# Routed expert rows regrouped so that every tile shares one per-block routing-weight expansion; row table shrunk and the mixer's term slots moved into the arena

A Trainium2 kernel in raw Bass, reviewed for correctness before it was run.

## The reference

~~~python
import numpy as np
import jax
import jax.numpy as jnp
def _softmax(x, axis=-1):
    return jax.nn.softmax(x, axis=axis)
def _gelu(x):
    return jax.nn.gelu(x, approximate=True)
def _silu(x):
    return jax.nn.silu(x)
def _sigmoid(x):
    return jax.nn.sigmoid(x)
def _layernorm(x, axis=-1, eps=1e-05):
    m = jnp.mean(x, axis=axis, keepdims=True)
    v = jnp.var(x, axis=axis, keepdims=True)
    return (x - m) / jnp.sqrt(v + eps)
def _scatter_add(tgt, idx, src, axis=0):
    return tgt.at[idx].add(src)
def _segment_sum(src, seg, n):
    return jax.ops.segment_sum(src, seg, n)
kernel_name = 'mk_macaron_d1_jaxref_r8_7ffc76'
def setup_inputs(seed: int=0):
    np.random.seed(seed)
    _w = jnp.asarray
    def _L0_attn_setup():
        import jax, jax.numpy as jnp
        import numpy as np
        B, L, R = (4, 256, 128)
        HID, EXP, K = (64, 2, 3)
        D = HID * EXP
        N = HID
        key = jax.random.key(seed)
        ks = jax.random.split(key, 16)
        g = lambda k, s: jax.random.normal(k, s, dtype=jnp.float32) * 0.02
        inp = {'up_x': jax.random.normal(ks[0], (B, L, R), dtype=jnp.float32), 'W_up': g(ks[1], (R, 2 * D)), 'b_up': g(ks[2], (2 * D,)), 'conv_w': g(ks[3], (D, K)), 'conv_b': g(ks[4], (D,)), 'W_delta': g(ks[5], (D, D)), 'b_delta': g(ks[6], (D,)), 'W_B': g(ks[7], (D, N)), 'b_B': g(ks[8], (N,)), 'W_C': g(ks[9], (D, N)), 'b_C': g(ks[10], (N,)), 'A_log': jnp.log(jnp.broadcast_to(jnp.arange(1, N + 1, dtype=jnp.float32), (D, N))), 'D_skip': jnp.ones((D,), dtype=jnp.float32), 'W_down': g(ks[11], (D, R)), 'b_down': g(ks[12], (R,))}
        return inp
    _L0_attn_in = _L0_attn_setup()
    def _L0_ffn_setup():
        import jax, jax.numpy as jnp
        import numpy as np
        H = 128
        I = 88
        E = 64
        TOP_K = 8
        NG = 8
        TOPK_GROUP = 4
        N_SHARED = 2
        ROUTED_SCALE = 2.5
        S_I = I * N_SHARED
        def _route(x, gate_w, gate_bias):
            T = x.shape[0]
            logits = x @ gate_w.T
            scores = jax.nn.sigmoid(logits)
            scores_for_choice = scores + gate_bias[None, :]
            grp = scores_for_choice.reshape(T, NG, E // NG)
            group_scores = jnp.sum(jax.lax.top_k(grp, 2)[0], axis=-1)
            _, gidx = jax.lax.top_k(group_scores, TOPK_GROUP)
            gmask = jnp.zeros((T, NG), dtype=scores.dtype).at[jnp.arange(T)[:, None], gidx].set(1.0)
            emask = jnp.repeat(gmask, E // NG, axis=1)
            masked = jnp.where(emask > 0, scores_for_choice, 0.0)
            _, topk_idx = jax.lax.top_k(masked, TOP_K)
            topk_w = jnp.take_along_axis(scores, topk_idx, axis=1)
            topk_w = topk_w / (jnp.sum(topk_w, axis=-1, keepdims=True) + 1e-20)
            topk_w = topk_w * ROUTED_SCALE
            rw = jnp.zeros((T, E), dtype=scores.dtype).at[jnp.arange(T)[:, None], topk_idx].add(topk_w)
            return rw
        def _mlp(x, gw, uw, dw):
            return jax.nn.silu(x @ gw.T) * (x @ uw.T) @ dw.T
        key = jax.random.key(seed)
        ks = jax.random.split(key, 10)
        sc = 0.02
        return {'hidden_states': jax.random.normal(ks[0], (1, 128, H), dtype=jnp.float32), 'gate_w': sc * jax.random.normal(ks[1], (E, H), dtype=jnp.float32), 'gate_bias': sc * jax.random.normal(ks[2], (E,), dtype=jnp.float32), 'Wg': sc * jax.random.normal(ks[3], (E, I, H), dtype=jnp.float32), 'Wu': sc * jax.random.normal(ks[4], (E, I, H), dtype=jnp.float32), 'Wd': sc * jax.random.normal(ks[5], (E, H, I), dtype=jnp.float32), 'Sg': sc * jax.random.normal(ks[6], (S_I, H), dtype=jnp.float32), 'Su': sc * jax.random.normal(ks[7], (S_I, H), dtype=jnp.float32), 'Sd': sc * jax.random.normal(ks[8], (H, S_I), dtype=jnp.float32)}
    _L0_ffn_in = _L0_ffn_setup()
    _d = {'L0_attn_up_x': _L0_attn_in['up_x'], 'L0_attn_W_up': _L0_attn_in['W_up'], 'L0_attn_b_up': _L0_attn_in['b_up'], 'L0_attn_conv_w': _L0_attn_in['conv_w'], 'L0_attn_conv_b': _L0_attn_in['conv_b'], 'L0_attn_W_delta': _L0_attn_in['W_delta'], 'L0_attn_b_delta': _L0_attn_in['b_delta'], 'L0_attn_W_B': _L0_attn_in['W_B'], 'L0_attn_b_B': _L0_attn_in['b_B'], 'L0_attn_W_C': _L0_attn_in['W_C'], 'L0_attn_b_C': _L0_attn_in['b_C'], 'L0_attn_A_log': _L0_attn_in['A_log'], 'L0_attn_D_skip': _L0_attn_in['D_skip'], 'L0_attn_W_down': _L0_attn_in['W_down'], 'L0_attn_b_down': _L0_attn_in['b_down'], 'L0_ffn_gate_w': _L0_ffn_in['gate_w'], 'L0_ffn_gate_bias': _L0_ffn_in['gate_bias'], 'L0_ffn_Wg': _L0_ffn_in['Wg'], 'L0_ffn_Wu': _L0_ffn_in['Wu'], 'L0_ffn_Wd': _L0_ffn_in['Wd'], 'L0_ffn_Sg': _L0_ffn_in['Sg'], 'L0_ffn_Su': _L0_ffn_in['Su'], 'L0_ffn_Sd': _L0_ffn_in['Sd']}
    _x0 = _d['L0_attn_up_x']
    _d['L0_attn_up_x'] = jax.random.normal(jax.random.fold_in(jax.random.key(seed), 1), (4, 1024, 128), dtype=_x0.dtype)
    del _x0
    return _d
def reference(L0_attn_up_x, L0_attn_W_up, L0_attn_b_up, L0_attn_conv_w, L0_attn_conv_b, L0_attn_W_delta, L0_attn_b_delta, L0_attn_W_B, L0_attn_b_B, L0_attn_W_C, L0_attn_b_C, L0_attn_A_log, L0_attn_D_skip, L0_attn_W_down, L0_attn_b_down, L0_ffn_gate_w, L0_ffn_gate_bias, L0_ffn_Wg, L0_ffn_Wu, L0_ffn_Wd, L0_ffn_Sg, L0_ffn_Su, L0_ffn_Sd):
    def _L0_attn_ref(up_x, W_up, b_up, conv_w, conv_b, W_delta, b_delta, W_B, b_B, W_C, b_C, A_log, D_skip, W_down, b_down):
        import jax, jax.numpy as jnp
        import numpy as np
        B, L, R = (4, 256, 128)
        HID, EXP, K = (64, 2, 3)
        D = HID * EXP
        N = HID
        Lq = up_x.shape[1]
        u = up_x @ W_up + b_up
        left, right = jnp.split(u, 2, axis=-1)
        xp = jnp.pad(left, ((0, 0), (K - 1, 0), (0, 0)))
        conv = sum((conv_w[:, k] * xp[:, k:k + Lq, :] for k in range(K))) + conv_b
        x = jax.nn.silu(conv)
        delta = jax.nn.softplus(x @ W_delta + b_delta)
        Bm = x @ W_B + b_B
        Cm = x @ W_C + b_C
        A = -jnp.exp(A_log)
        dA = jnp.exp(delta[..., None] * A)
        dBx = delta[..., None] * Bm[:, :, None, :] * x[..., None]
        def step(h, inputs):
            dA_t, dBx_t, C_t = inputs
            h = dA_t * h + dBx_t
            y_t = jnp.einsum('bdn,bn->bd', h, C_t)
            return (h, y_t)
        h0 = jnp.zeros((up_x.shape[0], D, N), dtype=x.dtype)
        _, ys = jax.lax.scan(step, h0, (jnp.swapaxes(dA, 0, 1), jnp.swapaxes(dBx, 0, 1), jnp.swapaxes(Cm, 0, 1)))
        y = jnp.swapaxes(ys, 0, 1) + D_skip * x
        gated = y * jax.nn.silu(right)
        return gated @ W_down + b_down
    def _L0_ffn_ref(hidden_states, gate_w, gate_bias, Wg, Wu, Wd, Sg, Su, Sd):
        import jax, jax.numpy as jnp
        import numpy as np
        H = 128
        I = 88
        E = 64
        TOP_K = 8
        NG = 8
        TOPK_GROUP = 4
        N_SHARED = 2
        ROUTED_SCALE = 2.5
        S_I = I * N_SHARED
        def _route(x, gate_w, gate_bias):
            T = x.shape[0]
            logits = x @ gate_w.T
            scores = jax.nn.sigmoid(logits)
            scores_for_choice = scores + gate_bias[None, :]
            grp = scores_for_choice.reshape(T, NG, E // NG)
            group_scores = jnp.sum(jax.lax.top_k(grp, 2)[0], axis=-1)
            _, gidx = jax.lax.top_k(group_scores, TOPK_GROUP)
            gmask = jnp.zeros((T, NG), dtype=scores.dtype).at[jnp.arange(T)[:, None], gidx].set(1.0)
            emask = jnp.repeat(gmask, E // NG, axis=1)
            masked = jnp.where(emask > 0, scores_for_choice, 0.0)
            _, topk_idx = jax.lax.top_k(masked, TOP_K)
            topk_w = jnp.take_along_axis(scores, topk_idx, axis=1)
            topk_w = topk_w / (jnp.sum(topk_w, axis=-1, keepdims=True) + 1e-20)
            topk_w = topk_w * ROUTED_SCALE
            rw = jnp.zeros((T, E), dtype=scores.dtype).at[jnp.arange(T)[:, None], topk_idx].add(topk_w)
            return rw
        def _mlp(x, gw, uw, dw):
            return jax.nn.silu(x @ gw.T) * (x @ uw.T) @ dw.T
        B, S, _ = hidden_states.shape
        x = hidden_states.reshape(B * S, H)
        rw = _route(x, gate_w, gate_bias)
        expert_out = jax.vmap(lambda gw_, uw_, dw_: _mlp(x, gw_, uw_, dw_))(Wg, Wu, Wd)
        routed = jnp.einsum('eth,te->th', expert_out, rw)
        shared = _mlp(x, Sg, Su, Sd)
        out = (routed + shared).reshape(B, S, H)
        return out
    x = L0_attn_up_x
    x = x + 0.5 * _L0_ffn_ref(_layernorm(x, axis=-1), L0_ffn_gate_w, L0_ffn_gate_bias, L0_ffn_Wg, L0_ffn_Wu, L0_ffn_Wd, L0_ffn_Sg, L0_ffn_Su, L0_ffn_Sd)
    x = x + _L0_attn_ref(_layernorm(x, axis=-1), L0_attn_W_up, L0_attn_b_up, L0_attn_conv_w, L0_attn_conv_b, L0_attn_W_delta, L0_attn_b_delta, L0_attn_W_B, L0_attn_b_B, L0_attn_W_C, L0_attn_b_C, L0_attn_A_log, L0_attn_D_skip, L0_attn_W_down, L0_attn_b_down)
    x = x + 0.5 * _L0_ffn_ref(_layernorm(x, axis=-1), L0_ffn_gate_w, L0_ffn_gate_bias, L0_ffn_Wg, L0_ffn_Wu, L0_ffn_Wd, L0_ffn_Sg, L0_ffn_Su, L0_ffn_Sd)
    return x
_drawn_inputs = setup_inputs
def setup_inputs(seed=0):
    import zlib
    import numpy as np
    out = dict(_drawn_inputs(seed))
    spreads = {'L0_attn_D_skip': (1.0, 0.6)}
    factors = {'L0_attn_W_up': 8.0,
     'L0_attn_b_up': 8.0,
     'L0_attn_conv_w': 8.0,
     'L0_attn_conv_b': 8.0,
     'L0_attn_W_delta': 8.0,
     'L0_attn_b_delta': 8.0,
     'L0_attn_W_B': 8.0,
     'L0_attn_b_B': 8.0,
     'L0_attn_W_C': 8.0,
     'L0_attn_b_C': 8.0,
     'L0_attn_A_log': 8.0,
     'L0_attn_W_down': 8.0,
     'L0_attn_b_down': 3.052,
     'L0_ffn_gate_w': 8.0,
     'L0_ffn_gate_bias': 8.0,
     'L0_ffn_Wg': 8.0,
     'L0_ffn_Wu': 8.0,
     'L0_ffn_Wd': 8.0,
     'L0_ffn_Sg': 8.0,
     'L0_ffn_Su': 8.0,
     'L0_ffn_Sd': 8.0}
    for name, (base, spread) in spreads.items():
        noise = np.random.default_rng([zlib.crc32(name.encode()), seed]).standard_normal(out[name].shape)
        drawn = base * np.exp(spread * noise) if base else spread * noise
        out[name] = jnp.asarray(drawn.astype(out[name].dtype))
    for name, factor in factors.items():
        out[name] = (out[name] * factor).astype(out[name].dtype)
    return out
~~~

## The kernel before

This version passed the check below.

Parts that the change does not touch are left out, as marked.

~~~python
from contextlib import ExitStack
import concourse.bass as bass
from concourse import mybir
F32 = mybir.dt.float32
F16 = mybir.dt.float16
ALU = mybir.AluOpType
ACT = mybir.ActivationFunctionType
AX_X = mybir.AxisListType.X
ds = bass.ds
P = 128
BATCH, SEQ = 4, 1024
TOKENS = BATCH * SEQ
BLK = 512
NBLK = TOKENS // BLK
HALVES = SEQ // BLK
SUB = BLK // P
HSLOTS = 4
HLAG = 3
PREP = 20
MAGIC = 0x5F3759DF
NEWTON = 3
SLOTS = 4
YLAG = 3
STATE = 64
TAPS = 3
EXPERTS, INNER, SHARED = 64, 88, 176
GROUPS, KEEP_GROUPS, TOPK = 8, 4, 8
PER_GROUP = EXPERTS // GROUPS
ROUTED_ROWS = EXPERTS * INNER
ROWS = ROUTED_ROWS + SHARED
ROUTED_TILES = ROUTED_ROWS // P
TILES = -(-ROWS // P)
LAST = ROWS - (TILES - 1) * P
ROUTED_SCALE = 2.5
EPS = 1e-5
WS = 64.0
PAD = 1e30
GONE = -1e30
GPAD = GROUPS + KEEP_GROUPS
V_UPL, V_UPR, V_TAP, V_CONV, V_DELTA, V_B, V_C, V_SKIP, V_DOWN = 0, 1, 2, 5, 6, 7, 8, 9, 10
NVEC = 11
def macaron(nc, x_in, w_up, w_delta, w_b2, w_c2, w_down, vecs_in, a_log, gate_wt, gate_bias,
            wg_in, wu_in, wd_in, wd_last, row_of_expert_in, one_hot_in, eye_in, eye16_in, out):
    ctx = ExitStack()
    with ctx:
        def sb(name, shape, dt=F32):
            return ctx.enter_context(nc.sbuf_tensor(name, shape, dt))
        def sem(name):
            return ctx.enter_context(nc.semaphore(name))
        x = sb("x", [P, TOKENS])
        wg = [sb(f"wg_{k}", [P, TILES * P], F16) for k in ("high", "low")]
        wu = [sb(f"wu_{k}", [P, TILES * P], F16) for k in ("high", "low")]
        wd = [sb(f"wd_{k}", [P, TILES * P], F16) for k in ("high", "low")]
        row_of_expert = sb("row_of_expert", [P, ROUTED_ROWS], F16)
        F1 = sb("F1", [P, TOKENS])
        F2 = sb("F2", [P, BATCH * (SEQ + TAPS - 1)])
        F3 = sb("F3", [P, TOKENS])
        F4 = sb("F4", [P, TOKENS])
        xh = F1[:, :].bitcast(F16)
        rwt = F2[:, :].bitcast(F16)
        delta = F1
        left, dx = F2, F2
        normed, conv_x = F3, F3
        gate = F4
        bs = sb("b_halves", [P, TOKENS], F16)
        cs = sb("c_halves", [P, TOKENS], F16)
        arena = sb("arena", [P, 6 * SEQ])
        silu_g = [arena[:, k * BLK:(k + 1) * BLK] for k in range(2)]
        prod = [arena[:, (2 + k) * BLK:(3 + k) * BLK] for k in range(2)]
        hid = [arena[:, (4 + k) * BLK:(5 + k) * BLK] for k in range(2)]
        halves = arena[:, 6 * BLK:(6 + HSLOTS + TILES - ROUTED_TILES) * BLK].bitcast(F16)
        hid_hi = [halves[:, 2 * k * BLK:(2 * k + 1) * BLK] for k in range(HSLOTS + TILES - ROUTED_TILES)]
        hid_lo = [halves[:, (2 * k + 1) * BLK:(2 * k + 2) * BLK] for k in range(HSLOTS + TILES - ROUTED_TILES)]
        decay = [arena[:, k * SEQ:(k + 1) * SEQ] for k in range(2)]
        state = [arena[:, (2 + k) * SEQ:(3 + k) * SEQ] for k in range(2)]
        table = row_of_expert[:, :].bitcast(F32)
        term = [arena[:, (4 + k) * SEQ:(5 + k) * SEQ] for k in range(2)] \
            + [table[:, k * SEQ:(k + 1) * SEQ] for k in range(2)]
        w_up_sb = sb("w_up_sb", [P, 2 * P])
        w_delta_sb = sb("w_delta_sb", [P, P])
        w_b_sb = sb("w_b_sb", [P, P])
        w_c_sb = sb("w_c_sb", [P, P])
        w_down_sb = sb("w_down_sb", [P, P])
        vecs = sb("vecs", [P, NVEC])
        a_neg = sb("a_neg", [P, STATE])
        gate_w_sb = sb("gate_w_sb", [P, EXPERTS])
        gate_b_sb = sb("gate_b_sb", [P, EXPERTS])
        one_hot = sb("one_hot", [P, STATE], F16)
        eye = sb("eye", [P, P])
        eye16 = sb("eye16", [P, P], F16)
        mean_w = sb("mean_w", [P, P])
        NE = SUB * EXPERTS
        NG = SUB * GROUPS
# ... lines 94 to 98 left out
        mn, ml = [bf[:, (5 * NE + k * NG * 2):(5 * NE + (k + 1) * NG * 2)] for k in range(2)]
        rwp = bs[:, 12 * NE:14 * NE].rearrange("p (t e) -> p t e", t=SUB)
        top8 = sb("top8", [P, 2, SUB, 8])
        gscore = sb("gscore", [P, SUB, GPAD])
        gleft = sb("gleft", [P, SUB, GPAD])
        gmask = sb("gmask", [P, NG])
        denom = sb("denom", [P, SUB])
        nt = NBLK * SUB
        var_t, tmp_t, rstd_t = [sb(f"rstd_{k}", [P, nt]) for k in range(3)]
        bank = ctx.enter_context(nc.psum_tensor("bank", [P, 8, BLK], F32))
        s_x = sem("x_loaded")
        s_small = sem("small_loaded")
        s_row = sem("row_table_loaded")
        s_stage = [sem(f"stage_loaded{k}") for k in range(4)]
        s_split = sem("weights_split")
        s_const = sem("constants_set")
        s_aneg = sem("a_neg_ready")
        s_out = sem("out_stored")
        s_mean, s_cent, s_sq, s_var, s_rstd, s_rstd_ps, s_xn = map(sem, (
            "mean_ready", "centred", "squared", "var_ready", "rstd_ready", "rstd_spread", "normed"))
        m_mean, m_cent, m_sq, m_var, m_newton, m_rstd, m_rstd_ps, m_norm = map(sem, (
            "m_mean_ready", "m_centred", "m_squared", "m_var_ready", "m_newton_chain", "m_rstd_ready",
            "m_rstd_spread", "m_normed"))
        s_xhi, s_xlo = sem("x_high"), sem("x_low")
        s_logit, s_expo, s_rwp, s_rwt_ps, s_rwt = map(sem, (
            "logits_ready", "exp_ready", "routing_ready", "routing_transposed", "routing_stored"))
        s_vec = sem("vector_chain")
        s_g, s_u, s_rw, s_silu, s_prod, s_hid, s_hhi, s_hlo, s_dn, s_xadd = map(sem, (
            "gate_rows", "up_rows", "weight_rows", "silu_ready", "product_ready", "hidden_ready",
# ... lines 128 to 141 left out
        CREDIT = {s_cent: 1, s_silu: 2, s_prod: 2, s_hid: 2, s_hlo: 2, s_dn: HSLOTS, s_xadd: 1, s_xlo: 1,
                  s_lsb: 2, s_gate: 2, s_rel: 2, s_bl: 4, s_dl: 1, s_scan: 2, s_crow: 1, s_term: 2,
                  s_yacc: SLOTS, s_skip: 1, s_xmix: 2, s_x1: 1, s_vec: 1, m_cent: 2, m_var: 2, m_norm: 2}
        def done(s, i):
            return CREDIT[s] + i + 1
        chunks = []
# ... lines 148 to 153 left out
            buf, at = stage_of[c % 4]
            return buf[0:chunks[c][4], at:at + chunks[c][2]]
        AT_MEAN, AT_CENT, AT_SQUARE, AT_VAR, AT_NEWTON, AT_SPREAD, AT_NORM, AT_LOGITS, AT_TANH, AT_ROUTE = \
            0, 1, 1, 2, 3, 6, 7, 8, 8, 9
        block = ctx.enter_context(nc.Block())
        @block.sync
        def _(sp):
            for k in range(4):
                w = TOKENS // 4
                sp.dma_start(x[:, k * w:(k + 1) * w], x_in[:, k * w:(k + 1) * w]).then_inc(s_x, 16)
            for dst, src in ((gate_w_sb, gate_wt), (gate_b_sb, gate_bias), (eye16, eye16_in), (vecs, vecs_in),
                             (a_neg, a_log), (w_up_sb, w_up), (w_delta_sb, w_delta), (w_b_sb, w_b2),
                             (w_c_sb, w_c2), (w_down_sb, w_down), (one_hot, one_hot_in), (eye, eye_in)):
                sp.dma_start(dst[:, :], src).then_inc(s_small, 16)
            for c, (w, at, n, src, rows) in enumerate(chunks):
                if c >= 4:
                    sp.wait_ge(s_split, c - 4 + 1)
                sp.dma_start(stage(c), src).then_inc(s_stage[c % 4], 16)
                if c == 3:
                    sp.dma_start(row_of_expert[:, :], row_of_expert_in).then_inc(s_row, 16)
            sp.wait_ge(s_yacc, done(s_yacc, BATCH * STATE - 1))
            sp.dma_start(row_of_expert[:, :], row_of_expert_in).then_inc(s_row, 16)
            with sp.Fori(0, NBLK) as blk:
                sp.wait_ge(s_xadd, done(s_xadd, NBLK + blk))
                sp.dma_start(out[:, ds(blk * BLK, BLK)], x[:, ds(blk * BLK, BLK)]).then_inc(s_out, 16)
            sp.wait_ge(s_out, 16 * NBLK)
        SMALL = 16 * 12
        NCONST = 8
        @block.tensor
        def _(pe):
            for s in (s_dn, s_yacc, m_var):
                pe.sem_inc(s, CREDIT[s])
            def mm(dst, lhsT, rhs, start=True, stop=True):
                return pe.matmul(dst, lhsT, rhs, start=start, stop=stop)
            def column_of_rstd(t):
                return rstd_t[:, t:t + 1].broadcast_to([P, P])
            def prepare(place, blk, r):
                if place == AT_MEAN:
                    mm(bank[:, 7, :], mean_w[:, :], x[:, ds(blk * BLK, BLK)]).then_inc(s_mean, 1)
                if place == AT_VAR:
                    pe.wait_ge(s_sq, r + 1)
# ... lines 195 to 197 left out
                if place == AT_SPREAD:
                    pe.wait_ge(s_rstd, r + 1)
                    for t in range(SUB):
                        i = mm(bank[:, 7, t * P:(t + 1) * P], column_of_rstd(t), eye[:, :])
                    i.then_inc(s_rstd_ps, 1)
                if place == AT_LOGITS:
                    pe.wait_ge(s_xn, r + 1)
                    for t in range(SUB):
                        i = mm(bank[:, 7, t * EXPERTS:(t + 1) * EXPERTS], xn[:, t * P:(t + 1) * P], gate_w_sb[:, :])
                    i.then_inc(s_logit, 1)
                if place == PREP:
                    pe.wait_ge(s_rwp, r + 1)
                    dst = bank[:, 7, 0:BLK // 2].bitcast(F16)
                    for t in range(SUB):
                        i = pe.transpose(dst[:, t * P:(t + 1) * P], rwp[:, t, :], eye16[:, :])
                    i.then_inc(s_rwt_ps, 1)
            def rows(blk, j, u, k, routed=True):
                hi, lo = xh[:, ds(blk * BLK, BLK)], xh[:, ds(blk * BLK + TOKENS, BLK)]
                def product(dst, w):
                    wh, wl = w[0][:, ds(j * P, P)], w[1][:, ds(j * P, P)]
                    mm(dst, wh, hi, True, False)
                    mm(dst, wh, lo, False, False)
                    return mm(dst, wl, hi, False, True)
                pe.wait_ge(s_silu, u + 1)
                product(bank[:, k, :], wg).then_inc(s_g, 1)
                pe.wait_ge(s_prod, u + 1)
                product(bank[:, 2 + k, :], wu).then_inc(s_u, 1)
                pe.wait_ge(s_hid, u + 1)
                if routed:
                    mm(bank[:, 4 + k, :], row_of_expert[:, ds(j * P, P)], rwt[:, ds(blk * BLK, BLK)])\
                        .then_inc(s_rw, 1)
            def down(j, u, slot, start=False, stop=False):
                pe.wait_ge(s_hlo, done(s_hlo, u))
                wh, wl = wd[0][:, ds(j * P, P)], wd[1][:, ds(j * P, P)]
                mm(bank[:, 6, :], wh, hid_hi[slot], start, False)
                mm(bank[:, 6, :], wh, hid_lo[slot], False, False)
                mm(bank[:, 6, :], wl, hid_hi[slot], False, stop).then_inc(s_dn, 1)
            def ffn(layer):
                for place in range(PREP + 1):
                    prepare(place, 0, layer * NBLK)
                if layer == 0:
                    pe.wait_ge(s_split, len(chunks))
                pe.wait_ge(s_row, 16 * (layer + 1))
                base = layer * NBLK * TILES
                def tiles(blk, last=False):
                    u = base + blk * TILES
                    def step(q, j, k, start=False, routed=True):
                        rows(blk, q + j, u + q + j, j % 2, routed)
                        d = q + j - HLAG
                        if start:
                            pe.wait_ge(s_xadd, layer * NBLK + blk + 1)
                        down(d, u + d, (k - HLAG) % HSLOTS, start=start)
                    step(0, HLAG, HLAG, start=True)
                    for place in range(PREP):
                        step(0, HSLOTS + place, place)
                        if not last:
                            prepare(place, blk + 1, layer * NBLK + blk + 1)
                    with pe.Fori(1 + PREP // HSLOTS, ROUTED_TILES // HSLOTS) as q:
                        for k in range(HSLOTS):
                            step(HSLOTS * q, k, k)
                    if not last:
                        prepare(PREP, blk + 1, layer * NBLK + blk + 1)
                    for j in range(ROUTED_TILES, TILES):
                        step(0, j, j, routed=False)
                    for k in range(HLAG):
                        if not last:
                            if k == 0:
                                pe.wait_ge(s_rwt, layer * NBLK + blk + 2)
                                pe.wait_ge(s_xlo, done(s_xlo, layer * NBLK + blk + 1))
                            rows(blk + 1, k, u + TILES + k, k % 2)
                        j = TILES - HLAG + k
                        down(j, u + j, j % HSLOTS if j < ROUTED_TILES else HSLOTS + j - ROUTED_TILES,
                             stop=(k == HLAG - 1))
                pe.wait_ge(s_rwt, layer * NBLK + 1)
                pe.wait_ge(s_xlo, done(s_xlo, layer * NBLK))
                for k in range(HLAG):
                    rows(0, k, base + k, k % 2)
                with pe.Fori(0, NBLK - 1) as blk:
                    tiles(blk)
                tiles(NBLK - 1, last=True)
            def mixer():
                def variance(n, k):
                    pe.wait_ge(m_sq, n + 1)
                    for t in range(SUB):
                        i = mm(bank[:, 2, ds(n * SUB + t, 1)], sqs[k][:, t * P:(t + 1) * P], mean_w[:, 0:1])
                    i.then_inc(m_var, 1)
                for k in range(2):
                    mm(bank[:, k, :], mean_w[:, :], x[:, k * BLK:(k + 1) * BLK]).then_inc(m_mean, 1)
                with pe.Fori(0, NBLK // 2 - 1) as n:
                    for k in range(2):
                        variance(2 * n + k, k)
                        pe.wait_ge(m_cent, 2 * n + k + 3)
                        mm(bank[:, k, :], mean_w[:, :], x[:, ds((2 * n + k + 2) * BLK, BLK)]).then_inc(m_mean, 1)
                for k in range(2):
                    variance(NBLK - 2 + k, k)
                pe.wait_ge(m_rstd, 1)
                for n in range(NBLK):
# ... lines 295 to 297 left out
                    i.then_inc(m_rstd_ps, 1)
                pe.wait_ge(m_norm, done(m_norm, NBLK - 1))
                with pe.Fori(0, BATCH) as b:
                    for h in range(HALVES):
                        n = b * HALVES + h
                        src = normed[:, ds(b * SEQ + h * BLK, BLK)]
                        pe.wait_ge(s_lsb, n + 1)
                        mm(bank[:, h, :], w_up_sb[:, 0:P], src).then_inc(s_l, 1)
                        pe.wait_ge(s_gate, n + 1)
                        mm(bank[:, 2 + h, :], w_up_sb[:, P:2 * P], src).then_inc(s_r, 1)
                pe.wait_ge(s_lsb, done(s_lsb, NBLK - 1))
                pe.wait_ge(s_gate, done(s_gate, NBLK - 1))
                with pe.Fori(0, BATCH) as b:
                    for h in range(HALVES):
                        n = b * HALVES + h
                        src = conv_x[:, ds(b * SEQ + h * BLK, BLK)]
                        pe.wait_ge(s_x1, done(s_x1, b))
                        pe.wait_ge(s_rel, n + 1)
                        mm(bank[:, h, :], w_delta_sb[:, :], src).then_inc(s_zd, 1)
                        pe.wait_ge(s_bl, 2 * n + 1)
                        mm(bank[:, 2 + h, :], w_b_sb[:, :], src).then_inc(s_zb, 1)
                        pe.wait_ge(s_bl, 2 * n + 2)
                        mm(bank[:, 4 + h, :], w_c_sb[:, :], src).then_inc(s_zc, 1)
                pe.wait_ge(s_bl, done(s_bl, 2 * NBLK - 1))
                pe.wait_ge(s_rel, done(s_rel, NBLK - 1))
                def pair(b, n, adds):
                    halves = [(h, *add) for add in adds for h in range(HALVES)]
                    def add_half():
# ... lines 326 to 328 left out
                        if h == 0:
                            if start:
                                pe.wait_ge(s_skip, b + 1)
                            pe.wait_ge(s_term, done(s_term, base + j))
                        i = mm(bank[:, 6 + h, :], eye[:, :], term[j % SLOTS][:, h * BLK:(h + 1) * BLK], start, stop)
                        if h == HALVES - 1:
                            i.then_inc(s_yacc, 1)
                    if n is None:
                        while halves:
                            add_half()
                        return
                    for stack, first, freed, ready in ((bs, 0, s_scan, s_bps), (cs, 4, s_crow, s_cps)):
                        for k in range(2):
                            at = n[0] + n[1] + k
                            sel = one_hot[:, ds(at, 1)].broadcast_to([P, P])
                            pe.wait_ge(freed, b * STATE + at + 1)
                            for h in range(HALVES):
                                to = first + h + (2 * k if stack is bs else 0)
                                i = mm(bank[:, to, :], sel, stack[:, ds(b * SEQ + h * BLK, BLK)])
                            i.then_inc(ready, 1)
                            for _ in range({(0, 0): 1, (0, 1): 0, (4, 0): 2, (4, 1): 1}[first, k]):
                                add_half()
                def states(b, first=False):
                    u = b * STATE
                    over = [] if first else [(u - STATE, STATE - YLAG + k, False, k == YLAG - 1) for k in range(YLAG)]
# ... lines 354 to 362 left out
                with pe.Fori(0, BATCH) as b:
                    for h in range(HALVES):
                        pe.wait_ge(s_gated, b + 1)
                        pe.wait_ge(s_xmix, b * HALVES + h + 1)
                        mm(bank[:, h, :], w_down_sb[:, :], gate[:, ds(b * SEQ + h * BLK, BLK)]).then_inc(s_mix, 1)
            pe.wait_ge(s_x, 64)
            pe.wait_ge(s_small, SMALL)
            pe.wait_ge(s_const, NCONST)
            ffn(0)
# ... lines 372 to 376 left out
        def _(act):
            for s in (s_silu, s_lsb, s_gate, s_rel, s_crow, s_x1):
                act.sem_inc(s, CREDIT[s])
            def prepare(place, blk, r):
# ... lines 381 to 388 left out
                if place == PREP:
                    act.wait_ge(s_rwt_ps, r + 1)
                    act.activation(rwt[:, ds(blk * BLK, BLK)], bank[:, 7, 0:BLK // 2].bitcast(F16), ACT.Copy)\
                        .then_inc(s_rwt, 1)
            def silu(u, k):
                act.wait_ge(s_g, u + 1)
                act.wait_ge(s_prod, u + 1)
                act.activation(silu_g[k], bank[:, k, :], ACT.Silu, scale=1.0 / WS).then_inc(s_silu, 1)
            def high(u, k, slot):
                act.wait_ge(s_hid, done(s_hid, u))
                act.wait_ge(s_dn, u + 1)
                act.activation(hid_hi[slot], hid[k], ACT.Copy).then_inc(s_hhi, 1)
            def ffn(layer):
                act.preload_act_table_set("silu_and_others")
                for place in range(PREP + 1):
                    prepare(place, 0, layer * NBLK)
                if layer == 0:
                    for c, (w, at, n, src, rows) in enumerate(chunks):
                        act.wait_ge(s_stage[c % 4], 16 * (c // 4 + 1))
                        act.activation(w[0][0:rows, at:at + n], stage(c), ACT.Copy, scale=WS).then_inc(s_whi, 1)
                base = layer * NBLK * TILES
                def tiles(blk, last=False):
                    u = base + blk * TILES
                    for j in range(HSLOTS + PREP):
# ... lines 413 to 430 left out
            def mixer():
                with act.Fori(0, NBLK // 2) as n:
                    for k in range(2):
                        act.wait_ge(m_cent, done(m_cent, 2 * n + k))
                        act.wait_ge(m_var, 2 * n + k + 1)
                        act.activation(sqs[k], normed[:, ds((2 * n + k) * BLK, BLK)], ACT.Square).then_inc(m_sq, 1)
# ... lines 437 to 474 left out
                with act.Fori(0, BATCH) as b:
                    with act.Fori(0, STATE // SLOTS) as q:
                        for k0 in range(0, SLOTS, 2):
                            for k in (k0, k0 + 1):
                                act.wait_ge(s_scan, b * STATE + SLOTS * q + k + 1)
                                act.activation(decay[k % 2], delta[:, ds(b * SEQ, SEQ)], ACT.Exp,
                                               scale=a_neg[:, ds(SLOTS * q + k, 1)]).then_inc(s_dec, 1)
                            for k in (k0, k0 + 1):
                                u = b * STATE + SLOTS * q + k
                                act.wait_ge(s_cps, u + 1)
                                act.wait_ge(s_yacc, u + 1)
                                act.activation(term[k].rearrange("p (h t) -> p h t", h=HALVES), bank[:, 4:6, :],
                                               ACT.Copy).then_inc(s_crow, 1)
            act.wait_ge(s_small, SMALL)
            act.wait_ge(s_const, NCONST)
            ffn(0)
# ... lines 491 to 493 left out
        def _(dve):
# ... lines 495 to 506 left out
            NEWTON_STEPS = 3 + 3 * NEWTON
            ROUTE_STEPS = 27
            CHAIN = NEWTON_STEPS + ROUTE_STEPS
            def prepare(place, blk, r):
# ... lines 511 to 513 left out
                if place == AT_NORM:
                    dve.wait_ge(s_rstd_ps, r + 1)
                    dve.wait_ge(s_xlo, r + 1)
                    dve.tensor_tensor(xn, cent, bank[:, 7, :], ALU.mult).then_inc(s_xn, 1)
                for first, count, at, places in ((0, NEWTON_STEPS, AT_NEWTON, AT_SPREAD - AT_NEWTON),
                                                 (NEWTON_STEPS, ROUTE_STEPS, AT_ROUTE, PREP - AT_ROUTE)):
# ... lines 520 to 523 left out
            def chain(r, lo, hi):
                n = [0]
                def chained(make, bare=False):
                    if lo <= n[0] < hi:
                        dve.wait_ge(s_vec, r * CHAIN + n[0] + 1)
# ... lines 529 to 571 left out
                tt(rest, rest, choice, ALU.not_equal)
                tt(score, score, rest, ALU.mult)
                chained(lambda: dve.tensor_reduce(denom[:, :], s3, AX_X, ALU.add))
                chained(lambda: dve.tensor_scalar(denom[:, :], denom[:, :], 1e-20, 1.0 / (ROUTED_SCALE * WS),
                                                  ALU.add, ALU.mult))
                chained(lambda: dve.reciprocal(denom[:, :], denom[:, :]))
                tt(s3, s3, denom[:, :].unsqueeze(2).broadcast_to([P, SUB, EXPERTS]), ALU.mult)
                chained(lambda: dve.tensor_copy(rwp[:, :, 0:EXPERTS], s3))
                tt(rwp[:, :, EXPERTS:], s3, rwp[:, :, 0:EXPERTS], ALU.subtract)
                assert n[0] == CHAIN, n[0]
                for last, ready in ((NEWTON_STEPS, s_rstd), (CHAIN, s_rwp)):
                    if lo < last <= hi:
                        dve.wait_ge(s_vec, r * CHAIN + last + 1)
                        dve.sem_inc(ready, 1)
            def hidden(u, k, rw=None):
                dve.wait_ge(s_silu, done(s_silu, u))
                dve.wait_ge(s_u, u + 1)
                dve.scalar_tensor_tensor(prod[k], bank[:, 2 + k, :], 1.0 / WS, silu_g[k], ALU.mult, ALU.mult)\
                    .then_inc(s_prod, 1)
                dve.wait_ge(s_prod, done(s_prod, u))
                dve.wait_ge(s_hlo, u + 1)
                if rw is not None:
                    dve.wait_ge(s_rw, rw + 1)
                    dve.tensor_tensor(hid[k], prod[k], bank[:, 4 + k, :], ALU.mult).then_inc(s_hid, 1)
                else:
                    dve.tensor_scalar(hid[k], prod[k], WS, None, ALU.mult).then_inc(s_hid, 1)
            def ffn(layer):
                for place in range(PREP + 1):
                    prepare(place, 0, layer * NBLK)
                if layer == 0:
                    for c, (w, at, n, src, rows) in enumerate(chunks):
                        dve.wait_ge(s_whi, c + 1)
                        dve.scalar_tensor_tensor(w[1][0:rows, at:at + n], stage(c), WS, w[0][0:rows, at:at + n],
                                                 ALU.mult, ALU.subtract).then_inc(s_split, 1)
                base, rbase = layer * NBLK * TILES, layer * NBLK * ROUTED_TILES
                def tiles(blk, last=False):
                    u, r = base + blk * TILES, rbase + blk * ROUTED_TILES
                    for j in range(HLAG, HSLOTS + PREP):
                        hidden(u + j, j % 2, r + j)
                        if not last and j >= HSLOTS:
                            prepare(j - HSLOTS, blk + 1, layer * NBLK + blk + 1)
                    with dve.Fori((HSLOTS + PREP) // 2, ROUTED_TILES // 2) as q:
                        for k in range(2):
                            hidden(u + 2 * q + k, k, r + 2 * q + k)
                    for j in range(ROUTED_TILES, TILES):
                        hidden(u + j, j % 2)
                    if not last:
                        for k in range(HLAG):
                            hidden(u + TILES + k, k % 2, r + ROUTED_TILES + k)
                    dve.wait_ge(s_dn, done(s_dn, u + TILES - 1))
                    xb = x[:, ds(blk * BLK, BLK)]
                    dve.scalar_tensor_tensor(xb, bank[:, 6, :], 0.5 / (WS * WS), xb, ALU.mult, ALU.add)\
                        .then_inc(s_xadd, 1)
                for k in range(HLAG):
                    hidden(base + k, k % 2, rbase + k)
                with dve.Fori(0, NBLK - 1) as blk:
                    tiles(blk)
                tiles(NBLK - 1, last=True)
            def mixer():
                lp = left[:, :].rearrange("p (b t) -> p b t", b=BATCH)
                dve.memset(lp[:, :, 0:TAPS - 1], 0.0).then_inc(s_pad, 1)
                with dve.Fori(0, NBLK // 2) as n:
                    for k in range(2):
                        at = ds((2 * n + k) * BLK, BLK)
                        dve.wait_ge(m_mean, 2 * n + k + 1)
                        dve.tensor_tensor(normed[:, at], x[:, at], bank[:, k, :], ALU.subtract).then_inc(m_cent, 1)
                count = [0]
                def chained(make):
                    make().then_inc(m_newton, 1)
                    count[0] += 1
                    dve.wait_ge(m_newton, count[0])
                dve.wait_ge(m_var, done(m_var, NBLK - 1))
                newton(chained, bank[:, 2, 0:NBLK * SUB], NBLK * SUB)
                dve.sem_inc(m_rstd, 1)
                for n in range(NBLK):
                    at = slice(n * BLK, (n + 1) * BLK)
                    dve.wait_ge(m_rstd_ps, n + 1)
                    dve.tensor_tensor(normed[:, at], normed[:, at], bank[:, 4 + n % 2, :], ALU.mult).then_inc(m_norm, 1)
                dve.wait_ge(s_pad, 1)
                with dve.Fori(0, BATCH) as b:
                    tap = [left[:, ds(b * (SEQ + TAPS - 1) + k, SEQ)] for k in range(TAPS)]
                    w = [vecs[:, V_TAP + k:V_TAP + k + 1] for k in range(TAPS)]
                    dve.wait_ge(s_lsb, done(s_lsb, b * HALVES + HALVES - 1))
                    dve.tensor_scalar(term[0], tap[0], w[0], None, ALU.mult).then_inc(s_taps, 1)
                    dve.wait_ge(s_taps, 2 * b + 1)
                    dve.scalar_tensor_tensor(term[1], tap[1], w[1], term[0], ALU.mult, ALU.add).then_inc(s_taps, 1)
                    dve.wait_ge(s_taps, 2 * b + 2)
                    dve.wait_ge(s_x1, b + 1)
                    dve.scalar_tensor_tensor(state[0], tap[2], w[2], term[1], ALU.mult, ALU.add).then_inc(s_conv, 1)
                dve.wait_ge(s_aneg, 1)
                dve.tensor_scalar(a_neg[:, :], a_neg[:, :], -1.0, None, ALU.mult).then_inc(s_aneg, 1)
                with dve.Fori(0, BATCH) as b:
                    for h in range(HALVES):
                        n = b * HALVES + h
                        at = b * SEQ + h * BLK
                        dve.wait_ge(s_rel, done(s_rel, n))
                        dve.tensor_tensor(delta[:, ds(at, BLK)], decay[0][:, 0:BLK], decay[1][:, 0:BLK], ALU.add)\
                            .then_inc(s_dl, 1)
                        dve.wait_ge(s_dl, done(s_dl, n))
                        dve.tensor_tensor(dx[:, ds(at, BLK)], delta[:, ds(at, BLK)], conv_x[:, ds(at, BLK)], ALU.mult)\
                            .then_inc(s_dxs, 1)
# ... lines 673 to 681 left out
                def pair(b, n):
                    for k in range(2):
                        dbx = bank[:, 2 * k:2 * k + 2, :]
                        dve.wait_ge(s_bps, b * STATE + n + k + 1)
                        dve.tensor_tensor(dbx, dbx, split(dx[:, ds(b * SEQ, SEQ)]), ALU.mult).then_inc(s_dbx, 1)
                    for k in range(2):
                        u = b * STATE + n + k
# ... lines 689 to 691 left out
                        dve.tensor_tensor_scan(state[k], decay[k],
                                               bank[:, 2 * k:2 * k + 2, :].rearrange("p h t -> p (h t)"),
                                               0.0, ALU.mult, ALU.add).then_inc(s_scan, 1)
                def finish(b):
                    at = b * SEQ
                    dve.wait_ge(s_yacc, done(s_yacc, b * STATE + STATE - 1))
                    dve.scalar_tensor_tensor(split(delta[:, ds(at, SEQ)]), split(conv_x[:, ds(at, SEQ)]),
                                             vecs[:, V_SKIP:V_SKIP + 1], bank[:, 6:8, :], ALU.mult, ALU.add)\
                        .then_inc(s_skip, 1)
                    dve.wait_ge(s_skip, done(s_skip, b))
                    dve.tensor_tensor(gate[:, ds(at, SEQ)], gate[:, ds(at, SEQ)], delta[:, ds(at, SEQ)], ALU.mult)\
                        .then_inc(s_gated, 1)
                def states(b, first=False):
                    pair(b, 0)
                    if not first:
# ... lines 707 to 720 left out
            dve.wait_ge(s_x, 64)
            dve.wait_ge(s_small, SMALL)
            dve.wait_ge(s_const, NCONST)
            ffn(0)
# ... lines 725 to 727 left out
        def _(pool):
# ... lines 729 to 735 left out
            for w in wd:
                pool.memset(w[:, (TILES - 1) * P:], 0.0).then_inc(s_const, 1)
            def ffn(layer):
                def prepare(blk, r):
                    pool.wait_ge(s_xhi, r + 1)
# ... lines 741 to 743 left out
                def low(u, k, slot):
                    pool.wait_ge(s_hhi, u + 1)
                    pool.tensor_tensor(hid_lo[slot], hid[k], hid_hi[slot], ALU.subtract).then_inc(s_hlo, 1)
                def tiles(blk, last=False):
                    u = base + blk * TILES
                    before = 1 + (AT_TANH + 2) // HSLOTS
# ... lines 750 to 763 left out
            ffn(0)
            with pool.Fori(0, BATCH * STATE // SLOTS) as q:
                for k in range(SLOTS):
                    u = SLOTS * q + k
                    pool.wait_ge(s_scan, done(s_scan, u))
                    pool.wait_ge(s_crow, done(s_crow, u))
                    pool.tensor_tensor(term[k], state[k % 2], term[k], ALU.mult).then_inc(s_term, 1)
            ffn(1)
_OUT = (P, TOKENS)
def kernel(**inputs):
    import numpy as np
    import concourse.bacc as bacc
    from concourse.bass_utils import run_bass_kernel_spmd as run
    a = {k.split("_", 2)[2]: np.asarray(v) for k, v in inputs.items()}
    rows = lambda w: w.reshape(-1, w.shape[-1])
    h = P
    col = lambda v: v.reshape(P, 1)
    twice = lambda v: np.concatenate([v, v], axis=-1)
    wd_rows = np.concatenate([a["Wd"].transpose(0, 2, 1).reshape(-1, h), a["Sd"].T], axis=0)
    full = (TILES - 1) * P
    expert_of_row = np.arange(ROUTED_ROWS) // INNER
    row_of_expert = (expert_of_row[None, :] == np.arange(EXPERTS)[:, None]).astype(np.float16)
    one_hot = np.eye(STATE, dtype=np.float16)
    arrays = {
        "x_in": a["up_x"].reshape(TOKENS, P).T,
        "w_up": a["W_up"],
        "w_delta": a["W_delta"],
        "w_b2": twice(a["W_B"]),
        "w_c2": twice(a["W_C"]),
        "w_down": a["W_down"],
        "vecs_in": np.concatenate([col(a["b_up"][:P]), col(a["b_up"][P:]), a["conv_w"], col(a["conv_b"]),
                                   col(a["b_delta"]), col(twice(a["b_B"])), col(twice(a["b_C"])),
                                   col(a["D_skip"]), col(a["b_down"])], axis=1),
        "a_log": a["A_log"],
        "gate_wt": a["gate_w"].T,
# ... lines 799 to 810 left out
    args = [nc.dram_tensor(k, v.shape, mybir.dt.from_np(v.dtype), kind="ExternalInput").ap()
            for k, v in arrays.items()]
    args.append(nc.dram_tensor("out", _OUT, F32, kind="ExternalOutput").ap())
# ... lines 814 to 817 left out
~~~

## The change

The routed gate, up and down rows are reordered on the host so that each 128-row tile holds two inner rows of each of the 64 experts. The map from expert to row is then the same for all 44 routed tiles, so the routing weights are expanded once per 512-token block into PSUM bank 4 instead of once per tile into banks 4 and 5. The expert table shrinks to 128 by 128, is loaded once with the small constants, and no longer has to be reloaded after the mixer. The two mixer term slots that lived in the old table move into a larger arena.

~~~diff
--- before.py
+++ after.py
@@ -50,9 +50,9 @@
         x = sb("x", [P, TOKENS])
         wg = [sb(f"wg_{k}", [P, TILES * P], F16) for k in ("high", "low")]
         wu = [sb(f"wu_{k}", [P, TILES * P], F16) for k in ("high", "low")]
         wd = [sb(f"wd_{k}", [P, TILES * P], F16) for k in ("high", "low")]
-        row_of_expert = sb("row_of_expert", [P, ROUTED_ROWS], F16)
+        row_of_expert = sb("row_of_expert", [P, P], F16)
         F1 = sb("F1", [P, TOKENS])
         F2 = sb("F2", [P, BATCH * (SEQ + TAPS - 1)])
         F3 = sb("F3", [P, TOKENS])
         F4 = sb("F4", [P, TOKENS])
@@ -63,20 +63,18 @@
         normed, conv_x = F3, F3
         gate = F4
         bs = sb("b_halves", [P, TOKENS], F16)
         cs = sb("c_halves", [P, TOKENS], F16)
-        arena = sb("arena", [P, 6 * SEQ])
+        arena = sb("arena", [P, (4 + SLOTS) * SEQ])
         silu_g = [arena[:, k * BLK:(k + 1) * BLK] for k in range(2)]
         prod = [arena[:, (2 + k) * BLK:(3 + k) * BLK] for k in range(2)]
         hid = [arena[:, (4 + k) * BLK:(5 + k) * BLK] for k in range(2)]
         halves = arena[:, 6 * BLK:(6 + HSLOTS + TILES - ROUTED_TILES) * BLK].bitcast(F16)
         hid_hi = [halves[:, 2 * k * BLK:(2 * k + 1) * BLK] for k in range(HSLOTS + TILES - ROUTED_TILES)]
         hid_lo = [halves[:, (2 * k + 1) * BLK:(2 * k + 2) * BLK] for k in range(HSLOTS + TILES - ROUTED_TILES)]
         decay = [arena[:, k * SEQ:(k + 1) * SEQ] for k in range(2)]
         state = [arena[:, (2 + k) * SEQ:(3 + k) * SEQ] for k in range(2)]
-        table = row_of_expert[:, :].bitcast(F32)
-        term = [arena[:, (4 + k) * SEQ:(5 + k) * SEQ] for k in range(2)] \
-            + [table[:, k * SEQ:(k + 1) * SEQ] for k in range(2)]
+        term = [arena[:, (4 + k) * SEQ:(5 + k) * SEQ] for k in range(SLOTS)]
         w_up_sb = sb("w_up_sb", [P, 2 * P])
         w_delta_sb = sb("w_delta_sb", [P, P])
         w_b_sb = sb("w_b_sb", [P, P])
         w_c_sb = sb("w_c_sb", [P, P])
@@ -107,9 +105,8 @@
         var_t, tmp_t, rstd_t = [sb(f"rstd_{k}", [P, nt]) for k in range(3)]
         bank = ctx.enter_context(nc.psum_tensor("bank", [P, 8, BLK], F32))
         s_x = sem("x_loaded")
         s_small = sem("small_loaded")
-        s_row = sem("row_table_loaded")
         s_stage = [sem(f"stage_loaded{k}") for k in range(4)]
         s_split = sem("weights_split")
         s_const = sem("constants_set")
         s_aneg = sem("a_neg_ready")
@@ -162,23 +159,19 @@
                 w = TOKENS // 4
                 sp.dma_start(x[:, k * w:(k + 1) * w], x_in[:, k * w:(k + 1) * w]).then_inc(s_x, 16)
             for dst, src in ((gate_w_sb, gate_wt), (gate_b_sb, gate_bias), (eye16, eye16_in), (vecs, vecs_in),
                              (a_neg, a_log), (w_up_sb, w_up), (w_delta_sb, w_delta), (w_b_sb, w_b2),
-                             (w_c_sb, w_c2), (w_down_sb, w_down), (one_hot, one_hot_in), (eye, eye_in)):
+                             (w_c_sb, w_c2), (w_down_sb, w_down), (one_hot, one_hot_in), (eye, eye_in), (row_of_expert, row_of_expert_in)):
                 sp.dma_start(dst[:, :], src).then_inc(s_small, 16)
             for c, (w, at, n, src, rows) in enumerate(chunks):
                 if c >= 4:
                     sp.wait_ge(s_split, c - 4 + 1)
                 sp.dma_start(stage(c), src).then_inc(s_stage[c % 4], 16)
-                if c == 3:
-                    sp.dma_start(row_of_expert[:, :], row_of_expert_in).then_inc(s_row, 16)
-            sp.wait_ge(s_yacc, done(s_yacc, BATCH * STATE - 1))
-            sp.dma_start(row_of_expert[:, :], row_of_expert_in).then_inc(s_row, 16)
             with sp.Fori(0, NBLK) as blk:
                 sp.wait_ge(s_xadd, done(s_xadd, NBLK + blk))
                 sp.dma_start(out[:, ds(blk * BLK, BLK)], x[:, ds(blk * BLK, BLK)]).then_inc(s_out, 16)
             sp.wait_ge(s_out, 16 * NBLK)
-        SMALL = 16 * 12
+        SMALL = 16 * 13
         NCONST = 8
         @block.tensor
         def _(pe):
             for s in (s_dn, s_yacc, m_var):
@@ -210,9 +203,14 @@
                     dst = bank[:, 7, 0:BLK // 2].bitcast(F16)
                     for t in range(SUB):
                         i = pe.transpose(dst[:, t * P:(t + 1) * P], rwp[:, t, :], eye16[:, :])
                     i.then_inc(s_rwt_ps, 1)
-            def rows(blk, j, u, k, routed=True):
+            def weight_rows(blk, n):
+                pe.wait_ge(s_rwt, n + 1)
+                if not (isinstance(n, int) and n == 0):
+                    pe.wait_ge(s_hid, done(s_hid, n * TILES - (TILES - ROUTED_TILES) - 1))
+                mm(bank[:, 4, :], row_of_expert[:, :], rwt[:, ds(blk * BLK, BLK)]).then_inc(s_rw, 1)
+            def rows(blk, j, u, k):
                 hi, lo = xh[:, ds(blk * BLK, BLK)], xh[:, ds(blk * BLK + TOKENS, BLK)]
                 def product(dst, w):
                     wh, wl = w[0][:, ds(j * P, P)], w[1][:, ds(j * P, P)]
                     mm(dst, wh, hi, True, False)
@@ -221,12 +219,8 @@
                 pe.wait_ge(s_silu, u + 1)
                 product(bank[:, k, :], wg).then_inc(s_g, 1)
                 pe.wait_ge(s_prod, u + 1)
                 product(bank[:, 2 + k, :], wu).then_inc(s_u, 1)
-                pe.wait_ge(s_hid, u + 1)
-                if routed:
-                    mm(bank[:, 4 + k, :], row_of_expert[:, ds(j * P, P)], rwt[:, ds(blk * BLK, BLK)])\
-                        .then_inc(s_rw, 1)
             def down(j, u, slot, start=False, stop=False):
                 pe.wait_ge(s_hlo, done(s_hlo, u))
                 wh, wl = wd[0][:, ds(j * P, P)], wd[1][:, ds(j * P, P)]
                 mm(bank[:, 6, :], wh, hid_hi[slot], start, False)
@@ -236,14 +230,13 @@
                 for place in range(PREP + 1):
                     prepare(place, 0, layer * NBLK)
                 if layer == 0:
                     pe.wait_ge(s_split, len(chunks))
-                pe.wait_ge(s_row, 16 * (layer + 1))
                 base = layer * NBLK * TILES
                 def tiles(blk, last=False):
                     u = base + blk * TILES
-                    def step(q, j, k, start=False, routed=True):
-                        rows(blk, q + j, u + q + j, j % 2, routed)
+                    def step(q, j, k, start=False):
+                        rows(blk, q + j, u + q + j, j % 2)
                         d = q + j - HLAG
                         if start:
                             pe.wait_ge(s_xadd, layer * NBLK + blk + 1)
                         down(d, u + d, (k - HLAG) % HSLOTS, start=start)
@@ -257,19 +250,19 @@
                             step(HSLOTS * q, k, k)
                     if not last:
                         prepare(PREP, blk + 1, layer * NBLK + blk + 1)
                     for j in range(ROUTED_TILES, TILES):
-                        step(0, j, j, routed=False)
+                        step(0, j, j)
                     for k in range(HLAG):
                         if not last:
                             if k == 0:
-                                pe.wait_ge(s_rwt, layer * NBLK + blk + 2)
+                                weight_rows(blk + 1, layer * NBLK + blk + 1)
                                 pe.wait_ge(s_xlo, done(s_xlo, layer * NBLK + blk + 1))
                             rows(blk + 1, k, u + TILES + k, k % 2)
                         j = TILES - HLAG + k
                         down(j, u + j, j % HSLOTS if j < ROUTED_TILES else HSLOTS + j - ROUTED_TILES,
                              stop=(k == HLAG - 1))
-                pe.wait_ge(s_rwt, layer * NBLK + 1)
+                weight_rows(0, layer * NBLK)
                 pe.wait_ge(s_xlo, done(s_xlo, layer * NBLK))
                 for k in range(HLAG):
                     rows(0, k, base + k, k % 2)
                 with pe.Fori(0, NBLK - 1) as blk:
@@ -582,18 +575,19 @@
                 for last, ready in ((NEWTON_STEPS, s_rstd), (CHAIN, s_rwp)):
                     if lo < last <= hi:
                         dve.wait_ge(s_vec, r * CHAIN + last + 1)
                         dve.sem_inc(ready, 1)
-            def hidden(u, k, rw=None):
+            def hidden(u, k, block=None, routed=True):
                 dve.wait_ge(s_silu, done(s_silu, u))
                 dve.wait_ge(s_u, u + 1)
                 dve.scalar_tensor_tensor(prod[k], bank[:, 2 + k, :], 1.0 / WS, silu_g[k], ALU.mult, ALU.mult)\
                     .then_inc(s_prod, 1)
                 dve.wait_ge(s_prod, done(s_prod, u))
                 dve.wait_ge(s_hlo, u + 1)
-                if rw is not None:
-                    dve.wait_ge(s_rw, rw + 1)
-                    dve.tensor_tensor(hid[k], prod[k], bank[:, 4 + k, :], ALU.mult).then_inc(s_hid, 1)
+                if block is not None:
+                    dve.wait_ge(s_rw, block + 1)
+                if routed:
+                    dve.tensor_tensor(hid[k], prod[k], bank[:, 4, :], ALU.mult).then_inc(s_hid, 1)
                 else:
                     dve.tensor_scalar(hid[k], prod[k], WS, None, ALU.mult).then_inc(s_hid, 1)
             def ffn(layer):
                 for place in range(PREP + 1):
@@ -602,29 +596,29 @@
                     for c, (w, at, n, src, rows) in enumerate(chunks):
                         dve.wait_ge(s_whi, c + 1)
                         dve.scalar_tensor_tensor(w[1][0:rows, at:at + n], stage(c), WS, w[0][0:rows, at:at + n],
                                                  ALU.mult, ALU.subtract).then_inc(s_split, 1)
-                base, rbase = layer * NBLK * TILES, layer * NBLK * ROUTED_TILES
+                base = layer * NBLK * TILES
                 def tiles(blk, last=False):
-                    u, r = base + blk * TILES, rbase + blk * ROUTED_TILES
+                    u = base + blk * TILES
                     for j in range(HLAG, HSLOTS + PREP):
-                        hidden(u + j, j % 2, r + j)
+                        hidden(u + j, j % 2)
                         if not last and j >= HSLOTS:
                             prepare(j - HSLOTS, blk + 1, layer * NBLK + blk + 1)
                     with dve.Fori((HSLOTS + PREP) // 2, ROUTED_TILES // 2) as q:
                         for k in range(2):
-                            hidden(u + 2 * q + k, k, r + 2 * q + k)
+                            hidden(u + 2 * q + k, k)
                     for j in range(ROUTED_TILES, TILES):
-                        hidden(u + j, j % 2)
+                        hidden(u + j, j % 2, routed=False)
                     if not last:
                         for k in range(HLAG):
-                            hidden(u + TILES + k, k % 2, r + ROUTED_TILES + k)
+                            hidden(u + TILES + k, k % 2, layer * NBLK + blk + 1 if k == 0 else None)
                     dve.wait_ge(s_dn, done(s_dn, u + TILES - 1))
                     xb = x[:, ds(blk * BLK, BLK)]
                     dve.scalar_tensor_tensor(xb, bank[:, 6, :], 0.5 / (WS * WS), xb, ALU.mult, ALU.add)\
                         .then_inc(s_xadd, 1)
                 for k in range(HLAG):
-                    hidden(base + k, k % 2, rbase + k)
+                    hidden(base + k, k % 2, layer * NBLK if k == 0 else None)
                 with dve.Fori(0, NBLK - 1) as blk:
                     tiles(blk)
                 tiles(NBLK - 1, last=True)
             def mixer():
@@ -774,16 +768,16 @@
     import numpy as np
     import concourse.bacc as bacc
     from concourse.bass_utils import run_bass_kernel_spmd as run
     a = {k.split("_", 2)[2]: np.asarray(v) for k, v in inputs.items()}
-    rows = lambda w: w.reshape(-1, w.shape[-1])
+    pairs = INNER // 2
+    rows = lambda w: w.reshape(EXPERTS, pairs, 2, P).transpose(1, 0, 2, 3).reshape(-1, P)
     h = P
     col = lambda v: v.reshape(P, 1)
     twice = lambda v: np.concatenate([v, v], axis=-1)
-    wd_rows = np.concatenate([a["Wd"].transpose(0, 2, 1).reshape(-1, h), a["Sd"].T], axis=0)
+    wd_rows = np.concatenate([rows(a["Wd"].transpose(0, 2, 1)), a["Sd"].T], axis=0)
     full = (TILES - 1) * P
-    expert_of_row = np.arange(ROUTED_ROWS) // INNER
-    row_of_expert = (expert_of_row[None, :] == np.arange(EXPERTS)[:, None]).astype(np.float16)
+    row_of_expert = np.repeat(np.eye(EXPERTS, dtype=np.float16), 2, axis=1)
     one_hot = np.eye(STATE, dtype=np.float16)
     arrays = {
         "x_in": a["up_x"].reshape(TOKENS, P).T,
         "w_up": a["W_up"],
~~~

## The check

The check is the build for the chip, then a run in the instruction-level simulator with its race detector on. The run must end, and the outputs must be finite and agree with the reference within bounds. The ways it can end:

A. it passes
B. a data race: two accesses to the same memory (SBUF, PSUM or DRAM) that nothing orders, a PSUM bank conflict among them
C. a semaphore race: a wait that different increments can meet, or an increment or clear that is not ordered with a wait and can change what the wait sees
D. deadlock or hang: instructions wait on each other for ever, whether the build finds the cycle, the simulator stops, or the run times out
E. NaN or inf turns up in an output or on the way
F. wrong values: finite, but they differ from the reference by more than the check allows
G. a read of memory that was never written or still holds another tile's data, or an access out of bounds
H. the build refuses the kernel: no space, an operand or instruction that the hardware rules do not allow, or a check of the builder such as low-precision accumulation
I. the chip stops the program with an error

## The review, before the run

**Bank 4, the riskiest area.** PE writes it in `weight_rows`, once per block. DVE reads it in 44 `hidden` calls.

RAW: `s_rw` rises by one per block. DVE waits `dve.wait_ge(s_rw, block + 1)` only at the block's first tile, and the later tiles follow on the same engine. The initial call passes `layer * NBLK` and the loop passes `layer * NBLK + blk + 1` when k is 0. These match PE's order of increments, 1 to 16 over both layers.

WAR: before overwriting, PE waits `done(s_hid, n * TILES - (TILES - ROUTED_TILES) - 1)`. With TILES = 46, ROUTED_TILES = 44 and credit 2, the index is 46n − 3. That is tile 43 of block n − 1, the last routed tile, and the threshold is 46n. Tiles 44 and 45 use `routed=False` and never read bank 4. At n = 8 the threshold is 368, and layer 0 ends at 370. Only n = 0 skips the wait, and bank 4 has no earlier reader there.

**Mixer use of bank 4.** ACT reads banks 4 and 5 for the C rows before `s_crow`. Pool waits on that before `s_term`, PE waits on `s_term` in its additions, and the last mixer loop also waits on `s_gated`. Layer 1's expansion comes after all of these.

**The removed `s_hid` wait in `rows`.** It guarded only banks 4 and 5. Bank k is still held by `s_silu >= u+1`, and bank 2+k by `s_prod >= u+1`. The hidden halves are held by `s_hlo` and `s_dn`, and bank 6 by `s_xadd`.

**Deadlock at the block boundary.** PE waits for hidden tile 43 before issuing tile 0 of the next block and before `down(43)`. By then rows 43 to 45 and downs up to 42 have been issued. `down(42)` already required `s_hlo` of tile 42, so DVE's condition on tile 41 is met. `silu(43)` needs product 41 and gate rows 43, both available. The `s_rwt` wait stands where it stood. DVE's wait for the new `s_rw` follows hidden 44 and 45, which do not need it. No cycle.

**Routing buffer.** `weight_rows` waits `s_rwt >= n + 1` before it reads `rwt`. That wait also keeps PE's next bank 7 write behind ACT's read, as before.

**Table load.** `SMALL` is 16 × 13 for 13 small transfers, and PE waits for the full total before `ffn(0)`. Nothing overwrites the table now, so dropping `s_row` and the reload loses no needed order. The output loop still waits on `s_xadd`.

**Arena.** It has 8 × 1024 words. The FFN halves end at 12 × 512 = 6144. `term[2]` and `term[3]` take 6144 to 8192, which nothing visible shares. `term[0]` and `term[1]` keep their old places. SBUF per partition changes by +8192 − 11008 bytes, so it shrinks.

**Layout.** `rows` yields index pair·128 + 2·expert + r, with 44 pairs. Column p of `np.repeat(np.eye(EXPERTS), 2, axis=1)` selects expert p // 2. Wd is transposed to expert, inner, hidden before the same function, so all three projections are permuted alike. Shared rows are appended after 5632, exactly 44 tiles.

**Numerics.** The high and low fp16 routing parts still contract over 128 partitions. Only the fp32 accumulation order in bank 6 changes. The bank 4 matmul starts fresh and fills all 512 columns.

**Expressions.** The new wait multiplies a composite loop value by an integer and subtracts; `2 * n + 1` and `u - STATE` already do the same.

**Least trust.** The omitted host lines that stack `row_of_expert` to 128 partitions and call `rows`. The old 64-row table needed the same stacking for its 128-partition destination, so the unchanged lines should fit. The bank 4 reuse wait comes second, and its count is exact.

A 92%, B 2%, C 1%, D 1.5%, E 0.3%, F 1.5%, G 0.4%, H 1.2%, I 0.1%

Forecast: A

## The result

The version passed the check.

## Which parts matter

Each of these was run through the same check:

- the change without its part at lines 111 to 180 (from `s_row = sem("row_table_loaded")`) of the kernel before: failed with a data race ("RaceCondition: Single-core race (core 0) / READ(row_of_expert) without proper synchronization with prior op WRITE(row_of_expert) that updates row_table_loaded to 32, but this READ only waited on row_table_loaded >= 16. The prior op is SDMA packets on HWDGE queue of SP (qSPDynamicHW) engines 0,1,2,3,4,5,6,7,8,9,10,11,12,13,14,15 (#27 on engine 0). / Prior Instruction I-86 :  SP DMACopy wait:S[term_added]>=260 out=[dt.float16@row_of_expert_set:[[128, 128], [1, 128]]] in=[dt.float16@row_of_expert_in_set:[[128, 128], [1, 128]]] queue=qSPDynamicHW mode=Copy o")

## Why

The change cuts the weight expansion from 44 matmuls per block to one, so one fill of bank 4 now serves 44 reads instead of one. It also makes the table read-only after its first load. Each half drops or moves waits that must be accounted for; a run tested only the second half.

**Table load, decided by a run.** `row_of_expert` used to lend its bytes to `term[2]` and `term[3]`. That is why SP waited for `s_yacc` to reach 260 (4 + 255 + 1) and loaded the table again. The change gives those slots their own arena space, drops the second load, and drops PE's wait on `s_row`. The run that put back the old semaphore and loads, while PE's wait stayed removed, failed with a data race. The tool names the SP copy with `wait:S[term_added]>=260` as the unordered write, which updates `row_table_loaded to 32`, against a read that waited only for 16. In the printed lines the table is read by PE alone, in `weight_rows`. The second load is therefore safe only with a wait such as the old `pe.wait_ge(s_row, 16 * (layer + 1))`, and that wait, unless another replaces it, can be dropped only when this load goes too and the first load is ordered in some other way.

The first load now shares `s_small` with twelve other transfers. PE waits for all of them: `SMALL = 16 * 13`. The Trainium skill's page "DMA: Bandwidth & Descriptors" says increments of several transfers in flight can mix on one semaphore, so only the full total proves that all have landed. Leaving 12 there would let PE start with one or more of the thirteen unfinished (not run).

**Bank 4, written again.** PE waits for `done(s_hid, n * TILES - (TILES - ROUTED_TILES) - 1)`. With credit 2, TILES 46 and ROUTED_TILES 44 this is 2 + (46n − 3) + 1 = 46n. That is tile 43 of the previous block, the last that multiplies by bank 4. One less, and this wait would no longer cover that tile's read (not run).

**Bank 4, read.** DVE waits `dve.wait_ge(s_rw, block + 1)` at the first tile of each block. PE raises `s_rw` once per block, 16 times over both layers. The other 43 tiles follow on the same engine, so they need no wait.

**No cycle.** In code order PE has issued rows 43 to 45 and `down(42)` before it waits for hidden tile 43. That tile needs the up rows 43, `silu(43)` and the low half of tile 41. All of these can finish without anything PE issues later.

**Layout.** `rows` puts two inner rows of each expert into every routed tile, and `np.repeat(np.eye(EXPERTS, dtype=np.float16), 2, axis=1)` maps column p to expert p // 2. Wd passes through the same `rows`. Permuting the gate and up rows but not the down rows would pair hidden rows with the wrong down rows and give wrong values (not run).

**Not settled.** Only one part was left out in a run, so the bank 4 wait, the `s_rw` placement and the host order rest on the full pass and on the counts above. The message does not show which line earns the read its credit of 16. No time was shown, so the gain is open.

## On a chip

The Trainium skill's page "PSUM — Partial Sum Buffer" says two engines on one bank and quadrant at once raise an error on the chip. The code orders PE's rewrite of bank 4 after DVE's last read by `s_hid`, so the pass and the counts agree, but no chip run is shown. Nothing shown tells how much time the 43 saved matmuls per block bring.

## The review in hindsight

The forecast of A was right. The review's main step, which no run tested by itself, was the bank 4 reuse count: the index 46n − 3 with credit 2 gives a threshold of 46n, which is the last routed tile of the previous block, while tiles 44 and 45 never read the bank. The deadlock check at the block boundary then showed that this wait asks for nothing PE has yet to issue.

The review also wrote "Nothing overwrites the table now, so dropping `s_row` and the reload loses no needed order." The run with the old loads put back supports this from the other side: once the second write exists and PE's wait is gone, the detector reports exactly that write. The review gave the point one sentence, which names both removals and the reason but does not spell out that they depend on each other. That is a small gap in emphasis, not an error. Its least-trusted place, the host stacking of the table, lies in lines left out, and the pass raises nothing against it.

## What to carry to other kernels

When a change deletes a wait, look for every access that the wait ordered and check that each is either gone or ordered by another wait. Here the wait on the table load could go because the second load went and the first moved under the wait for `SMALL`; putting the old loads back without the wait gave a data race on the second. When a transfer joins a group on one semaphore, raise the total in the same edit, since only the full total shows that all transfers have landed.
